# A change to a kernel

A Trainium2 kernel in raw Bass. Each change is traced through the code before it is run; then its result is given, and at the end why.

## The inputs

The reference program's inputs, by name, type and shape:

~~~text
x: float32 [32, 128, 128]
ctx_512: float32 [32, 128, 64]
g_xattn: float32 [1]
g_ffn: float32 [1]
L0_xattn_Wq: float32 [128, 1024]
L0_xattn_Wk: float32 [64, 1024]
L0_xattn_Wv: float32 [64, 1024]
L0_xattn_Wo: float32 [1024, 128]
L0_xattn_bo: float32 [128]
L0_ffn_gate_w: float32 [32, 128]
L0_ffn_gate_bias: float32 [32]
L0_ffn_expert_gate: float32 [32, 64, 128]
L0_ffn_expert_up: float32 [32, 64, 128]
L0_ffn_expert_down: float32 [32, 128, 64]
L0_ffn_shared_gate: float32 [128, 128]
L0_ffn_shared_up: float32 [128, 128]
L0_ffn_shared_down: float32 [128, 128]
~~~

## The kernel

This version passes the check below. Parts that the changes do not touch are left out, as marked.

~~~python
from contextlib import ExitStack
import concourse.bass as bass
from concourse import mybir
F32 = mybir.dt.float32
F32R = mybir.dt.float32r
BF16 = mybir.dt.bfloat16
I32 = mybir.dt.int32
ACT = mybir.ActivationFunctionType
ALU = mybir.AluOpType
AX_X = mybir.AxisListType.X
P = 128
NB = 32
D = 128
HEADS, HD, CD = 16, 64, 64
PAIRS = HEADS // 2
CB = 4
NCH = NB // CB
CT = CB * P
NE, EI = 32, 64
GROUPS, GE = 4, 8
GROUPS_TAKEN = 2
UNITS = NE // 2 + 1
FW = UNITS * P
WCOLS = 3 * FW
WSTEP = WCOLS // NB
SCALE = float(HD) ** -0.5
ROUTED_SCALING = 2.5
EPS = 1e-5
LOWEST, PICKED = -1.0e30, 3.0e38
GUESS_SCALE = 1.36 * 2.0 ** -66
NEWTON_STEPS = 3
RSTD_LEVELS = 3 + 3 * NEWTON_STEPS
RSTD_STEPS = RSTD_LEVELS + 1
ROUTE_STEPS = 48
WARM_UP, GAP_1, GAP_2, GAP_3 = 5, 1, 3, 1
LAG = 4
SLOTS = 6
ROUTE_FROM, ROUTE_PLACES = 2 * 3 + 1, 21
HIDS = 5
UPS = 3
WBC_SLOTS = 4
WBC_GROUPS = (UNITS - 1) // 2
WEIGHTS_AT = 14
X2_AT = 15
LN_AT = {0: range(0, 8), 1: range(8, RSTD_LEVELS)}
AHEAD = 2
STATS_AT = {2: (2,), 3: (3,), 4: (4,), 5: (5,), 6: (6, 7)}
NB_SEAM = (NCH - 2) * CB
SEAM = {4: (1, 4), 5: (4, 9), 6: (9, 15), 7: (15, 21)}
LATE = {NB - 2: 3, NB - 1: 8}
NORM_AT = {(4, 1): ((NB - 1, 0),), (5, 1): ((NB - 1, 1),)}
def build(nc, x, ctx_nat, ctx_t, g_xattn, g_ffn, wq_t, wk_t, wv_t, wo, bo, router_t, router_bias, experts, out):
    with ExitStack() as stack:
        def sb(name, shape, dt=F32):
            return stack.enter_context(nc.sbuf_tensor(name, shape, dt))
        def sem(name):
            return stack.enter_context(nc.semaphore(name))
        def raw(ap):
            return ap.bitcast(F32)
        def flat(ap, n):
            return ap.rearrange({3: "p a b -> p (a b)", 4: "p a b c -> p (a b c)"}[n])
# ... lines 62 to 65 left out
        gates = sb("gates", [P, 2])
        tanh_g = sb("tanh_g", [P, 2])
        bo_bc = sb("bo_bc", [P, D])
        bo_gated = sb("bo_gated", [P, D])
        area = sb("area", [P, 6, 1024])
        wq_pair, wk_diag, wv_diag, wo_pair = (
            area[:, i, :].rearrange("p (h n) -> p h n", h=PAIRS) for i in range(4))
        probs_t = area[:, 0:2, :].rearrange("p a n -> p (a n)").rearrange("p (k h n) -> p k h n", k=4, h=4)
# ... lines 74 to 77 left out
        result, y_t = tokens[:, 2 + HIDS, :], tokens[:, 3 + HIDS, :]
        a_hi = sb("a_hi", [P, PAIRS, P], F32R)
        a_lo = sb("a_lo", [P, PAIRS, P], F32R)
        c_pair = sb("c_pair", [P, PAIRS, D])
        ctx_keys = sb("ctx_keys", [P, CB, 3 * CD])
        u_odd = sb("u_odd", [P, 2, 2, CT])
# ... lines 84 to 109 left out
        x2t = sb("x2t", [P, CT])
        x2t_hi = sb("x2t_hi", [P, 2, CT], F32R)
        x2t_lo = sb("x2t_lo", [P, 2, CT], F32R)
        spare = sb("spare", [P, 2 * CB * NE])
        silu_low, risen = spare[:, 0:CB * NE], spare[:, CB * NE:2 * CB * NE]
        ln_large = spare[:, 0:8 * NB_SEAM].rearrange("p (k n) -> p k n", k=8)
        top_in_group = silu_low.rearrange("p (b g k) -> p b g k", b=CB, g=GROUPS)
        group_score = sb("group_score", [P, CB, GROUPS + 6])
        group_pick = sb("group_pick", [P, CB, 8])
        group_mask = sb("group_mask", [P, CB, GROUPS])
        masked = sb("masked", [P, CB, NE])
        expert_top = sb("expert_top", [P, CB, 8])
        expert_left = sb("expert_left", [P, CB, NE])
        weight = sb("weight", [P, CB, NE])
        weight_inv = sb("weight_inv", [P, CB])
        weight_rows = sb("weight_rows", [NE, CT])
        wbc = sb("wbc", [P, WBC_SLOTS, 2, CT])
        rows_dram = nc.dram_tensor("rows_dram", (NCH, NE, CT), F32, kind="Internal").ap()
        inverse_dram = nc.dram_tensor("inverse_dram", (2, 2, 2 * CT), F32, kind="Internal").ap()
        bank = [stack.enter_context(nc.psum_tensor(f"bank{i}", [P, 512], F32)) for i in range(8)]
        scores_ps, st_ps, u_ps, ut_ps, small_ps = bank[0:2], bank[2:4], bank[4:6], bank[6], bank[7]
        early_ps = ((bank[6:8], bank[4:6]), (bank[0:2], bank[4:6]))
        gate_ps, up_ps, route_ps, y_ps, misc_ps = bank[0:2], bank[2:5], bank[5], bank[6], bank[7]
        x_in = [sem("x_in0"), sem("x_in1")]
        wqk_in, wvo_in, small_in, router_in = sem("wqk_in"), sem("wvo_in"), sem("small_in"), sem("router_in")
        keys_in = [sem(f"keys_in{b}") for b in range(CB)]
        raw_in = [sem(f"raw_in{b}") for b in range(CB)]
        wraw_in = [sem("wraw_in0"), sem("wraw_in1")]
        maxrow_in = [sem("maxrow_in0"), sem("maxrow_in1")]
        result_free = sem("result_free")
        zeroed, const_step, const_ready = sem("zeroed"), sem("const_step"), sem("const_ready")
        neg_zeroed, neg_ready = sem("neg_zeroed"), sem("neg_ready")
        tanh_ready, bo_ready = sem("tanh_ready"), sem("bo_ready")
        fold_done, ahi_ready, alo_ready, c_ready = (
            sem("fold_done"), sem("ahi_ready"), sem("alo_ready"), sem("c_ready"))
        ln_step, xn_ready = [sem("ln_step"), sem("ln2_step")], sem("xn_ready")
        rstd_step, means_kept = [sem("rstd_step"), sem("rstd2_step")], sem("means_kept")
        xt_done, xhi_ready, xlo_ready = sem("xt_done"), sem("xhi_ready"), sem("xlo_ready")
        g_done, ghi_ready, glo_ready = sem("g_done"), sem("ghi_ready"), sem("glo_ready")
        ctxhi_ready, ctx_ready = sem("ctxhi_ready"), sem("ctx_ready")
        warm_ready = sem("warm_ready")
        waits_passed, loads_begun = sem("waits_passed"), sem("loads_begun")
        wsplit_hi, wsplit_ready = sem("wsplit_hi"), sem("wsplit_ready")
        smax_done, max_ready = sem("smax_done"), sem("max_ready")
        maxt_done, maxt_ready = sem("maxt_done"), sem("maxt_ready")
        st_done, exp_ready = sem("st_done"), sem("exp_ready")
# ... lines 156 to 170 left out
        def wait(eng, s, value):
            if isinstance(value, int) and value <= 0:
                return
            eng.wait_ge(s, value)
        x_dram = x.rearrange("b n d -> n b d")
        out_dram = out.rearrange("b n d -> n b d")
        def pairs_of(h):
            return slice(4 * h, 4 * h + 4)
        def rows(q):
            return slice(q * HD, q * HD + HD)
        def in_chunks(eng, body):
            body(0, True, False)
            with eng.Fori(1, NCH - 1) as c:
                body(c, False, False)
            body(NCH - 1, False, True)
        def in_all_chunks(body):
            for c in range(NCH):
                body(c, c % 2, c == 0, c == NCH - 1)
        def halved(half):
            return slice(half * CT // 2, (half + 1) * CT // 2)
        def routed_at(c, u, offset):
            return c + 1 < NCH and u == offset
# ... lines 193 to 197 left out
        def steps_before(c):
            return ROUTE_STEPS * c + (1 if c > 0 else 0)
        block = stack.enter_context(nc.Block())
        @block.sync
        def _(sp):
            def wait_first(s, value):
                wait(sp, s, value)
                sp.sem_inc(loads_begun, 1)
            def load_keys(b, t):
                sp.dma_start(ctx_keys[:, b, :].rearrange("m (k d) -> m k d", d=CD)[:, 0:3:2, :],
                             ctx_nat[:, bass.ds(t, 1), :].broadcast_to([P, 2, CD])).then_inc(keys_in[b], 16)
            def load_raw(b, tokens):
                sp.dma_start(ctx_raw[:, b, :], ctx_t[:, bass.ds(tokens, P)]).then_inc(raw_in[b], 16)
            def load_weights(slot, cols):
                sp.dma_start(w_raw[:, slot, :], experts[:, bass.ds(cols, WSTEP)]).then_inc(wraw_in[slot], 16)
# ... lines 213 to 223 left out
            def store_inverse(t, parity):
                wait_first(inverse_ready, t + 1)
                sp.dma_start(inverse_dram[parity].rearrange("q (p n) -> (q p) n", n=HEADS), inverse[:, parity, :])\
                    .then_inc(inverse_out, 16)
# ... lines 228 to 234 left out
            def load_diag(diag, w, q, arrived):
                sp.dma_start(diag[rows(q), :, q * CD:q * CD + CD],
                             w.rearrange("(p q r) n -> q r p n", q=2, r=HD)[q]).then_inc(arrived, 16)
            sp.dma_start(x_sb[:, 0:CB, :], x_dram[:, 0:CB, :]).then_inc(x_in[0], 16)
            sp.dma_start(wq_pair, wq_t.rearrange("(p r) n -> r p n", r=P)).then_inc(wqk_in, 16)
            sp.wait_ge(zeroed, 2)
            for q in range(2):
                load_diag(wk_diag, wk_t, q, wqk_in)
            load_raw(0, 0)
            for q in range(2):
                load_diag(wv_diag, wv_t, q, wvo_in)
            sp.dma_start(wo_pair, wo.rearrange("(p r) n -> r p n", r=P)).then_inc(wvo_in, 16)
            for n, g in enumerate((g_xattn, g_ffn)):
                sp.dma_start(gates[:, n:n + 1], g.rearrange("(a n) -> a n", a=1).broadcast_to([P, 1]))\
# ... lines 249 to 263 left out
            def attention(c, first, last):
                for b in range(CB):
                    t = CB * c + b
                    if not (last and b == CB - 1):
                        load_max_row(t + 1, (b + 1) % 2, t - 1)
                    if not (first and b == 0):
                        spread_sums(t - 1, (b - 1) % 2)
                    if not last:
                        wait_first(ctx_ready, t + 1)
                        load_raw(b, (t + CB) * P)
                    if not (last and b >= 2):
                        wait_first(wsplit_ready, t + 1)
                        load_weights(b % 2, (t + 2) * WSTEP)
                    if not (last and b > 0):
                        wait_first(u_done, 4 * t)
                        load_keys((b - 1) % CB, t - 1 + CB)
                    if not (first and b == 0):
                        store_inverse(t - 1, (b - 1) % 2)
                        spread_inverse(t - 1, (b - 1) % 2)
            in_chunks(sp, attention)
            def store_rows(c):
                wait_first(wt_ready, c + 1)
                sp.dma_start(rows_dram[bass.ds(c, 1), :, :].rearrange("a e n -> (a e) n"), weight_rows[:])\
                    .then_inc(rows_out, 16)
# ... lines 288 to 298 left out
            def store_result(c):
                wait_first(result_ready, c + 1)
                sp.dma_start(out_dram[:, bass.ds(c * CB, CB), :], result.rearrange("p (b d) -> p b d", b=CB))\
                    .then_inc(result_free, 16)
# ... lines 303 to 331 left out
        def _(pool):
            nc.gpsimd.memset(wk_diag, 0.0).then_inc(zeroed, 1)
            nc.gpsimd.memset(wv_diag, 0.0).then_inc(zeroed, 1)
            nc.gpsimd.memset(ones_col[:], 1.0).then_inc(const_step, 1)
            nc.gpsimd.memset(ident[:], 0.0).then_inc(const_step, 1)
# ... lines 337 to 362 left out
            def add_bias(t, c):
                pool.wait_ge(xn_ready, CB * (c + 1))
                tile = x_sb[:, bass.ds(t, 1), :].rearrange("p a d -> p (a d)")
                nc.gpsimd.tensor_tensor(tile, tile, bo_gated[:], ALU.add).then_inc(bias_added, 1)
# ... lines 367 to 370 left out
            def x2t_low(c, parity):
                pool.wait_ge(x2hi_ready, c + 1)
                nc.gpsimd.tensor_tensor(x2t_lo[:, parity, :], x2t[:], raw(x2t_hi[:, parity, :]), ALU.subtract)\
                    .then_inc(x2lo_ready, 1)
            def attention(c, first, last):
                for b in range(CB):
                    t = CB * c + b
                    split_weights(b % 2, t, 2 * c + b // 2, NB if last else t + CB)
                    add_bias(t, c)
                    if last and b == 2:
                        x2t_low(0, 0)
                    if not last:
                        split_context(b, t + CB, c + 1)
# ... lines 384 to 397 left out
        def _(act):
            def xt_high(i):
                act.wait_ge(xt_done, i + 1)
                wait(act, g_done, 8 * i)
                nc.scalar.activation(xnt_hi[:], ut_ps[:], ACT.Copy).then_inc(xhi_ready, 1)
            def g_high(g, ring, banks=range(4)):
                for j in banks:
                    act.wait_ge(g_done, 4 * g + j + 1)
                    wait(act, st_done, 8 * g - 8)
                    nc.scalar.activation(g_hi[:, ring, 2 * j:2 * j + 2, :],
                                         bank[j][:].rearrange("p (h n) -> p h n", h=2), ACT.Copy)\
                        .then_inc(ghi_ready, 1)
            def max_out(t, parity, loads_before):
                act.wait_ge(maxt_done, t + 1)
                wait(act, maxrow_in[parity], 32 * loads_before)
                nc.scalar.activation(max_t[:, parity, :], small_ps[0:HEADS, 0:P], ACT.Copy).then_inc(maxt_ready, 1)
            def u_out(t, parity, h, q):
                act.wait_ge(u_done, 4 * t + 2 * h + q + 1)
                wait(act, norm_ready[q], t - 1)
                held = slice(0, CD + 1 if q == 0 else P)
                nc.scalar.activation(u_raw[parity][held, q, h, :], u_ps[q][held, :], ACT.Copy).then_inc(u_ready, 1)
            def x2t_out(c, ps=misc_ps):
                act.wait_ge(xt_done, NCH + c + 1)
                wait(act, x2lo_ready, c)
                nc.scalar.activation(x2t[:], ps[:], ACT.Copy).then_inc(x2t_ready, 1)
            def x2t_high(c, parity):
                act.wait_ge(x2t_ready, c + 1)
                wait(act, up_done, UNITS * (c - 1))
                nc.scalar.activation(x2t_hi[:, parity, :], x2t[:], ACT.Copy).then_inc(x2hi_ready, 1)
            def sigmoid_high(c, ps=route_ps):
                act.wait_ge(logits_done, c + 1)
                nc.scalar.activation(ps[:, 3 * CB * NE:4 * CB * NE], ps[:, 0:CB * NE], ACT.Tanh, scale=0.5).then_inc(sig_ready, 1)
            def sigmoid_low(c, ps=route_ps):
                act.wait_ge(route_step, steps_before(c) + 1)
                nc.scalar.activation(silu_low, ps[:, CB * NE:2 * CB * NE], ACT.Silu if c > 0 else ACT.Exp)\
                    .then_inc(sig_ready, 1)
            for i in range(2):
                act.wait_ge(fold_done, i + 1)
                half = slice(4 * i, 4 * i + 4)
                nc.scalar.activation(a_hi[:, half, :], scores_ps[i][:].rearrange("p (h n) -> p h n", h=4), ACT.Copy,
                                     scale=SCALE).then_inc(ahi_ready, 1)
            xt_high(0)
            act.wait_ge(small_in, 16 * 3)
            nc.scalar.activation(tanh_g[:], gates[:], ACT.Tanh).then_inc(tanh_ready, 1)
            act.wait_ge(tanh_ready, 1)
            nc.scalar.activation(bo_gated[:], bo_bc[:], ACT.Copy, scale=tanh_g[:, 0:1]).then_inc(bo_ready, 1)
            g_high(0, 0)
            for i in range(2):
                act.wait_ge(fold_done, i + 3)
                nc.scalar.activation(c_pair[:, 4 * i:4 * i + 4, :], u_ps[i][:].rearrange("p (h n) -> p h n", h=4),
                                     ACT.Copy, scale=tanh_g[:, 0:1]).then_inc(c_ready, 1)
            g_high(1, 1, range(3))
            max_out(0, 0, 0)
            g_high(1, 1, range(3, 4))
            def exp_of(t, h, q):
                k = 2 * h + q
                act.wait_ge(st_done, 4 * t + k + 1)
                wait(act, u_done, 4 * t + k - 3)
                nc.scalar.activation(probs_t[:, k, :, :], st_ps[q][:].rearrange("p (h n) -> p h n", h=4), ACT.Exp)\
                    .then_inc(exp_ready, 1)
            def attention(c, first, last):
                for b in range(CB):
                    t = CB * c + b
                    exp_of(t, 0, 0)
                    exp_of(t, 0, 1)
                    if not (last and b == CB - 1):
                        max_out(t + 1, (b + 1) % 2, 2 * c + (b - 1) // 2 + 1)
                    if not (first and b == 0):
                        for q in range(2):
                            u_out(t - 1, (b - 1) % 2, 1, q)
                    if last and b == CB - 1:
                        x2t_out(1, scores_ps[1])
                    if not last and b == 1:
                        xt_high(c + 1)
                    if last and b == 1:
                        x2t_high(0, 0)
                    exp_of(t, 1, 0)
                    exp_of(t, 1, 1)
                    if last and b == 1:
                        sigmoid_high(0, ut_ps)
                    u_out(t, b % 2, 0, 0)
                    if b % 2 == 1 and not last:
                        g_high(2 * c + 2 + b // 2, b // 2)
                    u_out(t, b % 2, 0, 1)
                    if last and b == 0:
                        x2t_out(0, ut_ps)
                    if last and b == 1:
                        sigmoid_low(0, ut_ps)
            def weights_out(c, ps=misc_ps):
                act.wait_ge(wt_done, c + 1)
                wait(act, rows_out, 16 * c)
                nc.scalar.activation(weight_rows[:], ps[0:NE, :], ACT.Copy).then_inc(wt_ready, 1)
            in_chunks(act, attention)
            for q in range(2):
                u_out(NB - 1, (NB - 1) % 2, 1, q)
            weights_out(0, y_ps)
            def hidden_high(c, u):
                act.wait_ge(hid_ready, UNITS * c + u + 1)
                wait(act, down_done, free_of(SLOTS, c, u))
                nc.scalar.activation(hid_hi[:, u % SLOTS, :], hid[:, u % HIDS, :], ACT.Copy).then_inc(hidhi_ready, 1)
            def y_out(c, cols=slice(0, CT)):
                act.wait_ge(down_done, UNITS * (c + 1))
                nc.scalar.activation(y_t[:, cols], y_ps[:, cols], ACT.Copy).then_inc(yt_ready, 1)
            def experts_of(c, parity, first, last):
                for u in range(UNITS):
                    act.wait_ge(gate_done, UNITS * c + u + 1)
                    if u == 2:
                        act.wait_ge(hid_ready, UNITS * c + 1)
                    else:
                        wait(act, gated_ready, (UNITS - 1) * c + (u - 2 if u > 0 else 0))
                    nc.scalar.activation(silu_g[:, u % 2, :], gate_ps[u % 2][:], ACT.Silu).then_inc(silu_ready, 1)
                    if u >= 2:
# ... lines 510 to 530 left out
        def _(dve):
            def wait_first(s, value):
                dve.wait_ge(s, value)
                dve.sem_inc(waits_passed, 1)
            def tile_of(t):
                return x_sb[:, bass.ds(t, 1), :].rearrange("p a d -> p (a d)")
# ... lines 537 to 543 left out
            def batch_stats(t, b):
                wait_first(x2_ready, t + 1)
                nc.vector.bn_stats(bn6[:, 1, b, :], tile_of(t)).then_inc(ln_step[1], 1)
            def batch_mean(t, b):
                wait_first(ln_step[1], 2 * t + 1)
                nc.vector.bn_aggr(mean_var_now[:, b, :], bn6[:, 1, b, :]).then_inc(ln_step[1], 1)
            def keep_means(t):
                wait_first(ln_step[1], 2 * t + 2 * CB)
                nc.vector.tensor_copy(mean_var[:, 1, bass.ds(t, CB), :], mean_var_now[:]).then_inc(means_kept, 1)
            def rstd_level(which, n, batches, level):
                width = batches.stop - batches.start
                scratch = ln_small if width <= 2 * CB else ln_large
                v, w, bits, first_guess, odd_guess, even_guess, square, product = (
                    scratch[:, k, 0:width] for k in range(8))
                variance, base, stepped = mean_var[:, which, batches, 1], RSTD_STEPS * n, rstd_step[which]
                i, newton_op = divmod(level - 3, 3)
                if level == 0:
                    if which:
                        dve.wait_ge(means_kept, batches.stop // CB)
                    else:
                        dve.wait_ge(ln_step[0], 2 * batches.stop)
                    nc.vector.tensor_scalar(v, variance, EPS, None, ALU.add).then_inc(stepped, 1)
                    nc.vector.tensor_scalar(w, variance, EPS, -0.5, ALU.add, ALU.mult).then_inc(stepped, 1)
                elif level == 1:
                    dve.wait_ge(stepped, base + 2)
                    nc.vector.tensor_scalar(bits.bitcast(I32), v.bitcast(I32), 1, 0x7fffffff,
                                            ALU.logical_shift_right, ALU.bitwise_xor).then_inc(stepped, 1)
                elif level == 2:
                    dve.wait_ge(stepped, base + 3)
                    nc.vector.tensor_scalar(first_guess, bits, GUESS_SCALE, None, ALU.mult).then_inc(stepped, 1)
                else:
                    guesses = (first_guess, odd_guess, even_guess, rstd[:, which, batches])
                    dve.wait_ge(stepped, base + level + 1)
                    if newton_op == 0:
                        ins = nc.vector.tensor_tensor(square, guesses[i], guesses[i], ALU.mult)
                    elif newton_op == 1:
                        ins = nc.vector.tensor_tensor(product, square, w, ALU.mult)
                    else:
                        ins = nc.vector.scalar_tensor_tensor(guesses[i + 1], product, 1.5, guesses[i], ALU.add, ALU.mult)
                    ins.then_inc(stepped, 1)
            def apply(which, t):
                for b in range(CB):
# ... lines 586 to 588 left out
            def ln_apply(n, t):
                dve.wait_ge(rstd_step[0], RSTD_STEPS * (n + 1 if isinstance(n, int) and n < AHEAD else AHEAD + 1))
                wait(dve, xt_done, n)
                apply(0, t)
            def ln2_apply(n, t):
                dve.wait_ge(rstd_step[1], RSTD_STEPS * (1 if t < NB_SEAM else 2))
                wait(dve, xt_done, NCH + n)
                apply(1, t)
            def xt_low(i):
                dve.wait_ge(xhi_ready, i + 1)
                nc.vector.tensor_tensor(xnt_lo[:], ut_ps[:], raw(xnt_hi[:]), ALU.subtract).then_inc(xlo_ready, 1)
            def g_low(g, ring, banks=range(4)):
                for j in banks:
                    dve.wait_ge(ghi_ready, 4 * g + j + 1)
                    nc.vector.tensor_tensor(g_lo[:, ring, 2 * j:2 * j + 2, :],
                                            bank[j][:].rearrange("p (h n) -> p h n", h=2),
                                            raw(g_hi[:, ring, 2 * j:2 * j + 2, :]), ALU.subtract)\
                        .then_inc(glo_ready, 1)
            def take_max(t, parity, h, q, ps=scores_ps):
                dve.wait_ge(smax_done, 4 * t + 2 * h + q + 1)
                wait(dve, maxt_done, t - 1)
                first = q * PAIRS + 4 * h
                nc.vector.tensor_reduce(row_max[:, parity, first:first + 4],
                                        ps[q][:].rearrange("p (h m) -> p h m", h=4), AX_X, ALU.max)\
                    .then_inc(max_ready, 1)
            def invert(t, parity):
                dve.wait_ge(sums_in, 32 * t + 32)
                wait(dve, inverse_out, 16 * (t - 1))
                nc.vector.reciprocal(inverse[:, parity, :], sums[:, parity, :]).then_inc(inverse_ready, 1)
            def normalise(t, parity, q):
                dve.wait_ge(inverse_in, 32 * t + 32)
                wait(dve, attn_done, t - 1)
                nc.vector.tensor_tensor(u_t[rows(q), parity, :, :].rearrange("p i n -> p (i n)"),
                                        u_raw[parity][rows(q), q, :, :].rearrange("p h n -> p (h n)"),
                                        inverse_bc[rows(q), :, :].rearrange("p h n -> p (h n)"), ALU.mult)\
                    .then_inc(norm_ready[q], 1)
            def residual(t, projected=small_ps[:, D:2 * D]):
                dve.wait_ge(bias_added, t + 1)
                dve.wait_ge(attn_done, t + 1)
                tile = x_sb[:, bass.ds(t, 1), :].rearrange("p a d -> p (a d)")
                nc.vector.tensor_tensor(tile, projected, tile, ALU.add).then_inc(x2_ready, 1)
            def step(ins):
                ins.then_inc(route_step, 1)
                counted[0] += 1
            def so_far(c, alone=False):
                (wait_first if alone else dve.wait_ge)(route_step, steps_before(c) + counted[0])
            counted = [0]
            routed = [route_ps]
            def quarter(i):
                return routed[0][:, i * CB * NE:(i + 1) * CB * NE]
            def group_top():
                return quarter(1)[:, 0:CB * 8].rearrange("p (b k) -> p b k", k=8)
            def group_left():
                return quarter(1)[:, CB * 8:CB * (8 + GROUPS + 6)].rearrange("p (b k) -> p b k", k=GROUPS + 6)
            def weight_sum(i):
                return quarter(1)[:, CB * 24 + i * CB:CB * 24 + (i + 1) * CB]
            def by_tile(ap):
                return ap.rearrange("p (b e) -> p b e", e=NE)
            def logits_below(c, ps=route_ps):
                counted[0], routed[0] = 0, ps
                dve.wait_ge(sig_ready, 2 * c + 1)
                step(nc.vector.tensor_scalar(quarter(1), quarter(0), -1.0, None, ALU.min))
# ... lines 651 to 657 left out
            def sigmoid_low(c):
                so_far(c)
                step(nc.vector.tensor_tensor(quarter(1), silu_low, quarter(1), ALU.mult))
            def sigmoid_rise(c):
                so_far(c)
                step(nc.vector.tensor_tensor(risen, risen, quarter(1), ALU.subtract))
            def sigmoid_risen(c):
                so_far(c)
                step(nc.vector.scalar_tensor_tensor(risen, quarter(0), -1.0, risen, ALU.is_gt, ALU.mult))
            def scores_of(c):
                so_far(c)
                step(nc.vector.tensor_tensor(quarter(2), quarter(1), risen, ALU.add))
            def choices(c):
                so_far(c)
                step(nc.vector.tensor_tensor(by_tile(quarter(3)), by_tile(quarter(2)),
                                             bias_bc[:].unsqueeze(1).broadcast_to([P, CB, NE]), ALU.add))
            def best_in_groups(c):
                so_far(c, alone=True)
                for i in range(CB):
                    for g in range(GROUPS):
# ... lines 678 to 682 left out
            def best_groups(c):
                so_far(c, alone=True)
                for i in range(CB):
                    step(nc.vector.max(group_top()[:, i, :], group_score[:, i, :]))
            def take_groups(c):
                so_far(c)
                step(nc.vector.tensor_copy(group_pick[:, :, 0:GROUPS_TAKEN], group_top()[:, :, 0:GROUPS_TAKEN]))
            def mark_groups(c):
                so_far(c, alone=True)
                for i in range(CB):
                    step(nc.vector.match_replace(group_left()[:, i, :], group_pick[:, i, :], group_score[:, i, :], PICKED))
            def mask_groups(c):
                so_far(c)
                step(nc.vector.tensor_scalar(group_mask[:], group_left()[:, :, 0:GROUPS], PICKED, None, ALU.is_equal))
# ... lines 697 to 702 left out
            def best_experts(c):
                so_far(c, alone=True)
                for i in range(CB):
                    step(nc.vector.max(expert_top[:, i, :], masked[:, i, :]))
            def mark_experts(c):
                so_far(c, alone=True)
                for i in range(CB):
                    step(nc.vector.match_replace(expert_left[:, i, :], expert_top[:, i, :], masked[:, i, :], PICKED))
# ... lines 711 to 714 left out
            def picked_sum(c):
                so_far(c)
                step(nc.vector.tensor_reduce(weight_sum(0), by_tile(quarter(0)), AX_X, ALU.add))
            def picked_guard(c):
                so_far(c)
                step(nc.vector.tensor_scalar(weight_sum(1), weight_sum(0), 1e-20, None, ALU.add))
            def picked_inverse(c):
                so_far(c)
                step(nc.vector.reciprocal(weight_inv[:], weight_sum(1)))
# ... lines 724 to 726 left out
                wait(dve, wt_done, c)
                nc.vector.scalar_tensor_tensor(weight[:], by_tile(quarter(0)), ROUTED_SCALING,
                                               weight_inv[:].unsqueeze(2).broadcast_to([P, CB, NE]),
                                               ALU.mult, ALU.mult).then_inc(weight_ready, 1)
            route_levels = (
                logits_below, sigmoid_high, sigmoid_low, sigmoid_rise, sigmoid_risen, scores_of, choices,
                best_in_groups, group_scores, best_groups, take_groups, mark_groups, mask_groups, mask_experts,
                best_experts, mark_experts, picked_scores, picked_sum, picked_guard, picked_inverse, weights_of)
            def route_chunk_0(a, b):
                for level in route_levels[a:b]:
                    level(0)
            nc.vector.memset(c_pair[:, 0:4, :], 0.0).then_inc(warm_ready, 1)
            nc.vector.memset(raw(neg_ones[:]), 0.0).then_inc(neg_zeroed, 1)
            dve.wait_ge(neg_zeroed, 1)
            for q in range(2):
                nc.vector.memset(raw(neg_ones[q * HD:q * HD + 1, :]), -1.0).then_inc(neg_ready, 1)
            dve.wait_ge(x_in[0], 16)
            chunk_stats(0)
            for level in range(RSTD_LEVELS):
                rstd_level(0, 0, slice(0, CB), level)
            ln_apply(0, 0)
            for i in range(2):
                dve.wait_ge(ahi_ready, i + 1)
                half = slice(4 * i, 4 * i + 4)
                nc.vector.scalar_tensor_tensor(a_lo[:, half, :], scores_ps[i][:].rearrange("p (h n) -> p h n", h=4), SCALE,
                                               raw(a_hi[:, half, :]), ALU.mult, ALU.subtract).then_inc(alo_ready, 1)
            xt_low(0)
            g_low(0, 0)
            for h in range(2):
                for q in range(2):
                    take_max(0, 0, h, q, early_ps[0][h])
            g_low(1, 1)
            for h in range(2):
                for q in range(2):
                    take_max(1, 1, h, q, early_ps[1][h])
            dve.wait_ge(router_in, 32)
            dve.wait_ge(x_in[1], 16)
            dve.wait_ge(const_ready, 6)
            chunk_stats(1)
            def attention(c, first, last):
                for b in range(CB):
                    t = CB * c + b
                    for h in range(2):
                        step_of_chunk = 2 * b + h
                        if not (last and b >= 2):
                            for q in range(2):
                                take_max(t + 2, b % 2, h, q)
                        if h == 0 and not first:
                            batch_stats(t - CB, b)
                        if h == 1:
                            if not (first and b == 0):
                                invert(t - 1, (b - 1) % 2)
                            if not (first and b < 2):
                                normalise(t - 2, b % 2, 1)
                        if step_of_chunk == 2 and first:
                            ln_apply(1, CB)
                        if first:
                            for n in STATS_AT.get(step_of_chunk, ()):
                                chunk_stats(n)
                        if h == 1 and b % 2 == 1 and not last:
                            g_low(2 * c + 2 + b // 2, b // 2)
                        if h == 1:
                            if not (first and b < 3):
                                residual(t - 3)
                            if not first:
                                batch_mean(t - CB, b)
                                if b == CB - 1:
                                    keep_means(t - b - CB)
                        if first:
                            for level in LN_AT.get(step_of_chunk, ()):
                                rstd_level(0, 1, slice(CB, 2 * CB), level)
                        elif not last and step_of_chunk == 1:
                            ln_apply(c + 1, t - b + CB)
                        if last:
                            if step_of_chunk == 0:
                                for level in range(RSTD_LEVELS):
                                    rstd_level(1, 0, slice(0, NB_SEAM), level)
                                ln2_apply(0, 0)
                            if step_of_chunk == 4:
                                ln2_apply(1, CB)
                            if step_of_chunk in SEAM:
                                route_chunk_0(*SEAM[step_of_chunk])
                        if h == 0 and not (first and b < 2):
                            normalise(t - 2, b % 2, 0)
                        if step_of_chunk == 2 and not last:
                            xt_low(c + 1)
                        if step_of_chunk == 3 and last:
                            route_levels[0](0, ut_ps)
                        if first and step_of_chunk == 7:
                            for level in range(RSTD_LEVELS):
                                rstd_level(0, 2, slice(2 * CB, NB), level)
            in_chunks(dve, attention)
            residual(NB - 3)
            normalise(NB - 2, (NB - 2) % 2, 0)
            invert(NB - 1, (NB - 1) % 2)
            normalise(NB - 2, (NB - 2) % 2, 1)
            def levels_at(c, parity, u, place, first, last):
                if first:
                    for t, q in NORM_AT.get((u, place), ()):
                        normalise(t, t % 2, q)
                if first and place == 1:
                    for t, at in LATE.items():
                        if u == at:
                            residual(t, misc_ps[:, 0:D])
# ... lines 831 to 843 left out
                if not last and 0 <= at < places:
                    for level in route_levels[1 + at * levels // places:1 + (at + 1) * levels // places]:
                        level(c + 1)
            def result_of(c, half=None):
                cols, batches = slice(0, CT), slice(CB * c, CB * c + CB)
                if half is not None:
                    cols, batches = halved(half), slice(CB * c + half * CB // 2, CB * c + (half + 1) * CB // 2)
                dve.wait_ge(y_done, c + 1 + (half or 0))
                dve.wait_ge(result_free, 16 * c + 16)
                nc.vector.scalar_tensor_tensor(
                    result[:, cols], (route_ps if half else misc_ps)[:, cols], tanh_g[:, 1:2],
                    x_sb[:, batches, :].rearrange("p b d -> p (b d)"), ALU.mult, ALU.add)\
                    .then_inc(result_ready, 1)
# ... lines 857 to 893 left out
            for i in range(2):
                result_of(NCH - 1, i)
        @block.tensor
        def _(pe):
            def split_product(ps, w, x, start=True, stop=True):
                (wh, wl), (xh, xl) = w, x
                nc.tensor.matmul(ps, wh, xh, start=start, stop=False)
                nc.tensor.matmul(ps, wl, xh, start=False, stop=False)
                return nc.tensor.matmul(ps, wh, xl, start=False, stop=stop)
            def transpose_norm(n, ps):
                pe.wait_ge(xn_ready, CB * n + CB)
                for i in range(CB):
                    ins = nc.tensor.transpose(ps[:, i * P:(i + 1) * P], xn[:, i, :], ident[:])
                ins.then_inc(xt_done, 1)
            def g_project(ring, chunk, bank_free):
                pe.wait_ge(xlo_ready, chunk + 1)
                for j in range(4):
                    s, value = bank_free[j // 2]
                    wait(pe, s, value + j % 2)
                    if j % 2 == 0:
                        pe.wait_ge(alo_ready, j // 2 + 1)
                    for i in range(2):
                        p = 2 * j + i
                        cols = slice(ring * 2 * P, (ring + 1) * 2 * P)
                        ins = split_product(bank[j][:, i * 2 * P:(i + 1) * 2 * P],
                                            (a_hi[:, p, :], a_lo[:, p, :]), (xnt_hi[:, cols], xnt_lo[:, cols]))
                    ins.then_inc(g_done, 1)
            def max_scores(t, b, nth, h, ps=scores_ps):
                pe.wait_ge(ghi_ready, 4 * nth + 2 * h + 2)
                if ps is scores_ps:
                    if b % 2 == 0 and h == 0:
                        pe.wait_ge(glo_ready, 4 * nth + 2)
                    wait(pe, max_ready, 4 * t + 2 * h)
                pe.wait_ge(ctx_ready, t + 1)
                cols = slice((b % 2) * P, (b % 2 + 1) * P)
                for i in range(4):
                    for q in range(2):
                        ins = nc.tensor.matmul(ps[q][:, i * P:(i + 1) * P],
                                               g_hi[rows(q), (b // 2) % 2, 4 * h + i, cols], ctx_hi[rows(q), b % CB, :],
                                               start=True, stop=True)
                        if i == 3:
                            ins.then_inc(smax_done, 1)
            def transpose_max(t, parity):
                pe.wait_ge(max_ready, 4 * t + 4)
                wait(pe, x2_ready, t - 4)
                wait(pe, maxt_ready, t)
                nc.tensor.transpose(small_ps[0:HEADS, 0:P], row_max[:, parity, :], ident[:]).then_inc(maxt_done, 1)
            def scores(t, b, nth, h, loads, projections):
                if h == 0:
# ... lines 943 to 946 left out
                for q in range(2):
                    nc.tensor.matmul(st_ps[q][:], ctx_hi[rows(q), b, :], g_hi[rows(q), b // 2, pairs_of(h), cols],
                                     start=True, stop=False)
                for q in range(2):
                    nc.tensor.matmul(st_ps[q][:], ctx_lo[rows(q), b, :], g_hi[rows(q), b // 2, pairs_of(h), cols],
                                     start=False, stop=False)
                for q in range(2):
                    nc.tensor.matmul(st_ps[q][:], ctx_hi[rows(q), b, :], g_lo[rows(q), b // 2, pairs_of(h), cols],
                                     start=False, stop=False)
                for q in range(2):
                    nc.tensor.matmul(st_ps[q][:], neg_ones[rows(q), :], max_rows[rows(q), b % 2, pairs_of(h), :],
                                     start=False, stop=True).then_inc(st_done, 1)
            def weigh(t, b, h, q, loads):
                k = 2 * h + q
                pe.wait_ge(exp_ready, 4 * t + k + 1)
                wait(pe, u_ready, 4 * t + k - 1)
                if k == 0:
                    pe.wait_ge(keys_in[b], 16 * loads)
                keys = ctx_keys[:, b, 0:CD + 1] if q == 0 else ctx_keys[:, b, CD:3 * CD]
                nc.tensor.matmul(u_ps[q][0:CD + 1 if q == 0 else P, :], keys,
                                 probs_t[:, k, :, :].rearrange("p i n -> p (i n)"), start=True, stop=True).then_inc(u_done, 1)
            def route(c, ps):
                pe.wait_ge(x2t_ready, c + 1)
                for i in range(CB):
                    ins = nc.tensor.matmul(ps[:, i * NE:(i + 1) * NE], x2t[:, i * P:(i + 1) * P], router_w[:],
                                           start=True, stop=True)
                ins.then_inc(logits_done, 1)
            def transpose_weights(c, ps):
                pe.wait_ge(weight_ready, c + 1)
                for i in range(CB):
                    ins = nc.tensor.transpose(ps[0:NE, i * P:(i + 1) * P], weight[:, i, :], ident[:])
                ins.then_inc(wt_done, 1)
            def project_out(t, parity, maxima, ps=small_ps[:, D:2 * D]):
                for q in range(2):
                    pe.wait_ge(norm_ready[q], t + 1)
                pe.wait_ge(maxt_ready, maxima)
                for p in range(PAIRS):
                    ins = nc.tensor.matmul(ps, u_t[:, parity, p, :], c_pair[:, p, :], start=p == 0, stop=p == PAIRS - 1)
                ins.then_inc(attn_done, 1)
            def fold(left, right, banks):
                for i in range(2):
                    for j in range(4):
                        p = 4 * i + j
                        ins = nc.tensor.matmul(banks[i][:, j * P:(j + 1) * P], left[:, p, :], right[:, p, :],
                                               start=True, stop=True)
                    ins.then_inc(fold_done, 1)
            def keep_busy(products, ps=small_ps):
                for _ in range(products):
                    nc.tensor.matmul(ps[:], c_pair[:, 0, :], c_pair[:, 0:4, :], start=True, stop=True)
            pe.wait_ge(warm_ready, 1)
            keep_busy(WARM_UP)
            pe.wait_ge(wqk_in, 16 * 3)
            fold(wq_pair, wk_diag, scores_ps)
            pe.wait_ge(const_ready, 6)
            transpose_norm(0, ut_ps)
            keep_busy(GAP_1)
            g_project(0, 0, ((glo_ready, -2), (glo_ready, -2)))
            pe.wait_ge(wvo_in, 16 * 3)
            fold(wv_diag, wo_pair, u_ps)
            max_scores(0, 0, 0, 0, early_ps[0][0])
            pe.wait_ge(c_ready, 2)
            max_scores(0, 0, 0, 1, early_ps[0][1])
            g_project(1, 0, ((glo_ready, 1), (glo_ready, 3)))
            transpose_max(0, 0)
            pe.wait_ge(maxt_ready, 1)
            pe.wait_ge(glo_ready, 4 + 2)
            max_scores(1, 1, 0, 0, early_ps[1][0])
            max_scores(1, 1, 0, 1, early_ps[1][1])
            keep_busy(GAP_2)
            def attention(c, first, last):
                for b in range(CB):
                    t = CB * c + b
                    started = not (first and b == 0)
                    if started and not (last and b >= 2):
                        max_scores(t + 2, b + 2, 2 * c + (b + 2) // 2, 0)
                    scores(t, b, 2 * c + b // 2, 0, 2 * c + b // 2 + 1,
                           {0: 2 * c + 2, 2: None if last else 2 * c + 3}.get(b))
                    if not started:
                        max_scores(t + 2, b + 2, 2 * c + (b + 2) // 2, 0)
                    if not (last and b == CB - 1):
                        transpose_max(t + 1, (b + 1) % 2)
                    if not started:
                        keep_busy(GAP_3, ut_ps)
                    if started:
                        for q in range(2):
                            weigh(t - 1, (b - 1) % CB, 1, q, c + (b > 0))
                    if b == 1 and not last:
                        transpose_norm(c + 1, ut_ps)
                    if last and b == 1:
                        route(0, ut_ps)
                    if last and b == CB - 1:
                        pe.wait_ge(max_ready, 4 * NB)
                        transpose_norm(c + 2, scores_ps[1])
                    if last and b == CB - 1:
                        pe.wait_ge(x2_ready, t - 3)
                    if not (first and b < 3):
                        project_out(t - 3, (b + 1) % 2, t + 1 if last and b == CB - 1 else t + 2)
                    if not (last and b >= 2):
                        max_scores(t + 2, b + 2, 2 * c + (b + 2) // 2, 1)
                    scores(t, b, 2 * c + b // 2, 1, 2 * c + b // 2 + 1, None)
                    weigh(t, b, 0, 0, c + 1)
                    if last and b == 0:
                        transpose_norm(c + 1, ut_ps)
                    if b % 2 == 1 and not last:
                        g_project(b // 2, c + 1, ((max_ready, 4 * (t + 2) + 3), (exp_ready, 4 * t + 3)))
                    weigh(t, b, 0, 1, c + 1)
            pe.wait_ge(neg_ready, 2)
# ... lines 1054 to 1060 left out
            def weight_halves(kind, u):
                cols = slice(kind * FW + u * P, kind * FW + (u + 1) * P)
                return w_hi[:, cols], w_lo[:, cols]
            x2_halves = [(x2t_hi[:, i, :], x2t_lo[:, i, :]) for i in range(2)]
            def down(c, u):
# ... lines 1066 to 1072 left out
                split_product(y_ps[:], weight_halves(2, u), (hid_hi[:, u % SLOTS, :], hid_lo[:, u % SLOTS, :]),
                              start=u == 0, stop=u == UNITS - 1).then_inc(down_done, 1)
            def transpose_y(c, half=None):
                pe.wait_ge(yt_ready, c + 1 + (half or 0))
                ps = route_ps if half else misc_ps
                for i in range(CB) if half is None else range(half * CB // 2, (half + 1) * CB // 2):
                    ins = nc.tensor.transpose(ps[:, i * P:(i + 1) * P], y_t[:, i * P:(i + 1) * P], ident[:])
                ins.then_inc(y_done, 1)
            def experts_of(c, parity, first, last):
                for u in range(UNITS):
# ... lines 1083 to 1128 left out
def kernel(x, ctx_512, g_xattn, g_ffn, L0_xattn_Wq, L0_xattn_Wk, L0_xattn_Wv, L0_xattn_Wo, L0_xattn_bo,
# ... lines 1130 to 1136 left out
    def up(w, shared):
        return np.concatenate([np.asarray(shared).T, np.asarray(w).reshape(NE * EI, D).T], axis=1)
# ... lines 1139 to 1143 left out
    arrays = {
        "x": lay(x), "ctx_nat": lay(ctx.transpose(1, 0, 2)), "ctx_t": lay(np.tile(ctx.reshape(NB * P, CD).T, (2, 1))),
# ... lines 1146 to 1151 left out
    ins = [nc.dram_tensor(n, a.shape, F32, kind="ExternalInput").ap() for n, a in arrays.items()]
    out = nc.dram_tensor("out", (NB, P, D), F32, kind="ExternalOutput").ap()
    build(nc, *ins, out)
    r = run_bass_kernel_spmd(nc, [arrays], core_ids=[0])
    return r.results[0]["out"]
~~~

## The check

Each version is built for the chip and then run in the instruction-level simulator with its race detector on. The run must end, and the outputs must be finite and agree with the reference within bounds. A version can fail by a data race, a semaphore race, a deadlock, NaN or inf, wrong values, a read of memory that it has not written, or a refusal by the build. The simulator fills memory that was never written with NaN and refuses most reads of bytes that still belong to an earlier tile.

## Change 1, to the kernel above

~~~diff
--- before.py
+++ after.py
@@ -32,7 +32,7 @@
 RSTD_LEVELS = 3 + 3 * NEWTON_STEPS
 RSTD_STEPS = RSTD_LEVELS + 1
 ROUTE_STEPS = 48
-WARM_UP, GAP_1, GAP_2, GAP_3 = 5, 1, 3, 1
+WARM_UP, GAP = 5, 1
 LAG = 4
 SLOTS = 6
 ROUTE_FROM, ROUTE_PLACES = 2 * 3 + 1, 21
@@ -128,6 +128,7 @@
         inverse_dram = nc.dram_tensor("inverse_dram", (2, 2, 2 * CT), F32, kind="Internal").ap()
         bank = [stack.enter_context(nc.psum_tensor(f"bank{i}", [P, 512], F32)) for i in range(8)]
         scores_ps, st_ps, u_ps, ut_ps, small_ps = bank[0:2], bank[2:4], bank[4:6], bank[6], bank[7]
+        fold_ps = (bank[0], bank[2])
         early_ps = ((bank[6:8], bank[4:6]), (bank[0:2], bank[4:6]))
         gate_ps, up_ps, route_ps, y_ps, misc_ps = bank[0:2], bank[2:5], bank[5], bank[6], bank[7]
         x_in = [sem("x_in0"), sem("x_in1")]
@@ -431,24 +432,27 @@
                 act.wait_ge(route_step, steps_before(c) + 1)
                 nc.scalar.activation(silu_low, ps[:, CB * NE:2 * CB * NE], ACT.Silu if c > 0 else ACT.Exp)\
                     .then_inc(sig_ready, 1)
-            for i in range(2):
+            def a_high(i):
                 act.wait_ge(fold_done, i + 1)
                 half = slice(4 * i, 4 * i + 4)
-                nc.scalar.activation(a_hi[:, half, :], scores_ps[i][:].rearrange("p (h n) -> p h n", h=4), ACT.Copy,
+                nc.scalar.activation(a_hi[:, half, :], fold_ps[i][:].rearrange("p (h n) -> p h n", h=4), ACT.Copy,
                                      scale=SCALE).then_inc(ahi_ready, 1)
+            a_high(0)
             xt_high(0)
+            a_high(1)
             act.wait_ge(small_in, 16 * 3)
             nc.scalar.activation(tanh_g[:], gates[:], ACT.Tanh).then_inc(tanh_ready, 1)
             act.wait_ge(tanh_ready, 1)
             nc.scalar.activation(bo_gated[:], bo_bc[:], ACT.Copy, scale=tanh_g[:, 0:1]).then_inc(bo_ready, 1)
             g_high(0, 0)
-            for i in range(2):
-                act.wait_ge(fold_done, i + 3)
-                nc.scalar.activation(c_pair[:, 4 * i:4 * i + 4, :], u_ps[i][:].rearrange("p (h n) -> p h n", h=4),
-                                     ACT.Copy, scale=tanh_g[:, 0:1]).then_inc(c_ready, 1)
             g_high(1, 1, range(3))
             max_out(0, 0, 0)
             g_high(1, 1, range(3, 4))
+            for i in range(2):
+                act.wait_ge(fold_done, i + 3)
+                nc.scalar.activation(c_pair[:, 4 * i:4 * i + 4, :],
+                                     early_ps[0][0][i][:].rearrange("p (h n) -> p h n", h=4),
+                                     ACT.Copy, scale=tanh_g[:, 0:1]).then_inc(c_ready, 1)
             def exp_of(t, h, q):
                 k = 2 * h + q
                 act.wait_ge(st_done, 4 * t + k + 1)
@@ -745,12 +749,14 @@
             for level in range(RSTD_LEVELS):
                 rstd_level(0, 0, slice(0, CB), level)
             ln_apply(0, 0)
-            for i in range(2):
+            def a_low(i):
                 dve.wait_ge(ahi_ready, i + 1)
                 half = slice(4 * i, 4 * i + 4)
-                nc.vector.scalar_tensor_tensor(a_lo[:, half, :], scores_ps[i][:].rearrange("p (h n) -> p h n", h=4), SCALE,
+                nc.vector.scalar_tensor_tensor(a_lo[:, half, :], fold_ps[i][:].rearrange("p (h n) -> p h n", h=4), SCALE,
                                                raw(a_hi[:, half, :]), ALU.mult, ALU.subtract).then_inc(alo_ready, 1)
+            a_low(0)
             xt_low(0)
+            a_low(1)
             g_low(0, 0)
             for h in range(2):
                 for q in range(2):
@@ -774,6 +780,8 @@
                         if h == 0 and not first:
                             batch_stats(t - CB, b)
                         if h == 1:
+                            if first and b >= 2:
+                                normalise(t - 2, b % 2, 0)
                             if not (first and b == 0):
                                 invert(t - 1, (b - 1) % 2)
                             if not (first and b < 2):
@@ -806,7 +814,7 @@
                                 ln2_apply(1, CB)
                             if step_of_chunk in SEAM:
                                 route_chunk_0(*SEAM[step_of_chunk])
-                        if h == 0 and not (first and b < 2):
+                        if h == 0 and not first:
                             normalise(t - 2, b % 2, 0)
                         if step_of_chunk == 2 and not last:
                             xt_low(c + 1)
@@ -983,28 +991,23 @@
                 for p in range(PAIRS):
                     ins = nc.tensor.matmul(ps, u_t[:, parity, p, :], c_pair[:, p, :], start=p == 0, stop=p == PAIRS - 1)
                 ins.then_inc(attn_done, 1)
-            def fold(left, right, banks):
-                for i in range(2):
-                    for j in range(4):
-                        p = 4 * i + j
-                        ins = nc.tensor.matmul(banks[i][:, j * P:(j + 1) * P], left[:, p, :], right[:, p, :],
-                                               start=True, stop=True)
-                    ins.then_inc(fold_done, 1)
-            def keep_busy(products, ps=small_ps):
+            def fold(left, right, i, ps):
+                for j in range(4):
+                    p = 4 * i + j
+                    ins = nc.tensor.matmul(ps[:, j * P:(j + 1) * P], left[:, p, :], right[:, p, :], start=True, stop=True)
+                ins.then_inc(fold_done, 1)
+            def keep_busy(products, weights, ps):
                 for _ in range(products):
-                    nc.tensor.matmul(ps[:], c_pair[:, 0, :], c_pair[:, 0:4, :], start=True, stop=True)
+                    nc.tensor.matmul(ps[:], weights[:, 0, :], weights[:, 0:4, :], start=True, stop=True)
             pe.wait_ge(warm_ready, 1)
-            keep_busy(WARM_UP)
+            keep_busy(WARM_UP, c_pair, small_ps)
             pe.wait_ge(wqk_in, 16 * 3)
-            fold(wq_pair, wk_diag, scores_ps)
+            fold(wq_pair, wk_diag, 0, fold_ps[0])
             pe.wait_ge(const_ready, 6)
             transpose_norm(0, ut_ps)
-            keep_busy(GAP_1)
+            fold(wq_pair, wk_diag, 1, fold_ps[1])
             g_project(0, 0, ((glo_ready, -2), (glo_ready, -2)))
-            pe.wait_ge(wvo_in, 16 * 3)
-            fold(wv_diag, wo_pair, u_ps)
             max_scores(0, 0, 0, 0, early_ps[0][0])
-            pe.wait_ge(c_ready, 2)
             max_scores(0, 0, 0, 1, early_ps[0][1])
             g_project(1, 0, ((glo_ready, 1), (glo_ready, 3)))
             transpose_max(0, 0)
@@ -1012,7 +1015,11 @@
             pe.wait_ge(glo_ready, 4 + 2)
             max_scores(1, 1, 0, 0, early_ps[1][0])
             max_scores(1, 1, 0, 1, early_ps[1][1])
-            keep_busy(GAP_2)
+            pe.wait_ge(wvo_in, 16 * 3)
+            pe.wait_ge(max_ready, 2)
+            for i in range(2):
+                fold(wv_diag, wo_pair, i, early_ps[0][0][i])
+            keep_busy(GAP, wo_pair, st_ps[0])
             def attention(c, first, last):
                 for b in range(CB):
                     t = CB * c + b
@@ -1023,10 +1030,12 @@
                            {0: 2 * c + 2, 2: None if last else 2 * c + 3}.get(b))
                     if not started:
                         max_scores(t + 2, b + 2, 2 * c + (b + 2) // 2, 0)
+                    if not started:
+                        pe.wait_ge(c_ready, 2)
                     if not (last and b == CB - 1):
                         transpose_max(t + 1, (b + 1) % 2)
                     if not started:
-                        keep_busy(GAP_3, ut_ps)
+                        keep_busy(GAP, c_pair, ut_ps)
                     if started:
                         for q in range(2):
                             weigh(t - 1, (b - 1) % CB, 1, q, c + (b > 0))
~~~

### Trace

1. Diff, in order.
- Constants: `GAP_1, GAP_2, GAP_3` = 1, 3, 1 become one `GAP` = 1.
- `fold_ps = (bank[0], bank[2])` is new.
- ACT: `a_high(0)`, `xt_high(0)`, `a_high(1)`. The `c_pair` evacuation moves behind `g_high(1, 1, range(3, 4))` and reads `early_ps[0][0]`, banks 6 and 7.
- DVE: `a_low(0)`, `xt_low(0)`, `a_low(1)`, reading banks 0 and 2.
- DVE, first chunk, b = 2, 3: `normalise(t - 2, b % 2, 0)` moves from the h = 0 part to the start of h = 1's inversions.
- PE: `fold` works one half at a time. Fold 0 of the queries goes to bank 0 and fold 1 to bank 2, after the transpose. The value folds move behind `max_scores(1, ...)`, into banks 6 and 7, with waits `wvo_in` 48 and `max_ready` 2. `keep_busy(GAP, wo_pair, st_ps[0])` replaces the GAP_2 products on `small_ps`.
- PE, t = 0: `c_ready` 2 is waited before `transpose_max(1, 1)`; GAP_3 becomes `keep_busy(GAP, c_pair, ut_ps)`.

2. Query folds. PE writes bank 0 (fold_done 1), then bank 6 by `transpose_norm`, then bank 2 (fold_done 2). ACT waits fold_done 1, xt_done 1, fold_done 2 in that same order. DVE waits ahi_ready 1, xhi_ready 1, ahi_ready 2. No cycle: each ACT wait is on earlier PE work. Could `g_project(0, 0)` overwrite a fold still being read? For j = 0 it waits alo_ready 1, which follows both reads of bank 0. For j = 2 it waits alo_ready 2, which follows both reads of bank 2. Banks 1 and 3 have no earlier user. The halves p = 0..3 and 4..7 match those waits.

3. Early maxima. `max_scores(0, ..., 0, early_ps[0][0])` writes banks 6 and 7. Bank 6 was read by `xt_high(0)` and `xt_low(0)`; `g_project` waited xlo_ready 1, so those reads are over. Bank 7 only held warm-up products of PE itself, whose matmuls complete in order. `max_scores(0, ..., 1)` writes banks 4 and 5, which no longer hold value folds, so the removed early `c_ready` wait protected nothing there.

4. `g_project(1, 0)` waits glo_ready 1, 2, 3, 4 for j = 0..3, one per bank, so group 0's outputs in banks 0..3 have been read. It then fills banks 0..3 with group 1. Their readers are ACT `g_high(1, 1, range(3))` plus `range(3, 4)`, and DVE `g_low(1, 1)`, which brings glo_ready to 5, 6, 7, 8 for banks 0, 1, 2, 3.

5. Next on PE: `transpose_max(0, 0)` waits max_ready 4, so all four maxima of t = 0 are taken; it writes bank 7. PE then waits maxt_ready 1 and glo_ready 6. `max_scores(1, 1, 0, 0)` goes into banks 0 and 1, free at glo_ready 5 and 6. h = 1 goes into banks 4 and 5, free at max_ready 4.

6. Value folds into banks 6 and 7. Bank 6 was read by `take_max(0, 0, 0, 0)`, bank 7 by its q = 1 twin and by `max_out(0, 0, 0)`. max_ready 4 and maxt_ready 1 precede the folds, so `max_ready` 2 is redundant and the writes are ordered. ACT then waits fold_done 3 and 4, the right totals after two query folds. `c_pair` was last read by the warm-up matmuls, which PE completes before its later folds; its write is ordered too. Lines 74 to 77 are left out, so any other view that shares `wv_diag` or `wo_pair` cannot be checked.

7. Now `keep_busy(GAP, wo_pair, st_ps[0])`. `st_ps` is `bank[2:4]`, so the single 512-column matmul with `start=True` overwrites all of bank 2. Bank 2 holds group 1's j = 2 product. Has it been read? ACT's read, `g_high` j = 2, comes before `max_out(0, 0, 0)` on ACT, a strict FIFO, and PE waited maxt_ready 1, so that reader is covered.

8. The DVE reader is `g_low(1, 1)` at j = 2, `nc.vector.tensor_tensor(g_lo[...], bank[j]...)`, whose completion makes glo_ready 7. PE's highest glo_ready wait so far is 4 + 2 = 6. Could another wait imply 7? max_ready 4 comes from the four `take_max(0, ...)` calls, which stand before `g_low(1, 1)` on DVE. maxt_ready 1 depends on max_ready 4 and ACT, and ACT never waits for glo_ready in this stretch. `wvo_in` counts DMAs issued behind `zeroed`, a Pool signal. ghi_ready 4 and ctx_ready 2 are no DVE subtractions in the printed lines; `split_context` is partly left out, but nothing printed ties it to glo_ready. The fold waits `max_ready` 2, not 5, where 5 would have followed `g_low(1, 1)`. Nothing printed therefore orders DVE's read of bank 2 before PE's write to it.

9. Does a later guard help? `scores(0, ..., projections=2)` has its wait partly left out and follows this matmul; a wait there comes after the write. Before the change this filler wrote bank 7, which maxt_ready 1 had freed. The Trainium skill's PSUM page says that a TensorE write and a VectorE access to one bank and quadrant at once raise a collision, and the hardware does not arbitrate. The read could also return filler products instead of G. Eight fold matmuls stand in between and make the overlap less likely in time, but they create no dependency.

10. t = 0 in the loop. After c_ready 2, `transpose_max(1, 1)` writes bank 7 and the filler writes bank 6: both ACT reads of the folds are finished. ACT reaches the `c_pair` copies before `exp_of(0, 0, 0)`, and these need only folds already issued, so no cycle arises.

11. Moved normalise. At t = 2, h = 1, `normalise(0, 0, 0)` runs; ACT's `u_out(2, 0, 0, 0)` needs norm_ready[0] of 1, and DVE's preceding `take_max(4, 0, 1, q)` needs only PE maxima issued before `scores` h = 1. At t = 3 `normalise(1, 1, 0)` runs, and `project_out(0)` needs only the earlier count 1. At t = 4, `normalise(2, 0, 0)` follows in h = 0, so no tile is skipped or doubled: 0, 1, 2, onward. The remaining waits in `spread_inverse` are left out.

12. Weighing. The re-banked folds, the `c_pair` move and the moved normalise close on printed waits. The filler on bank 2 does not: it needs glo_ready 7 and PE has only 6. The forecast is a data race on bank 2 between PE's `keep_busy` write and DVE's `g_low(1, 1)` read, ahead of any wrong value.

Verdict before the run: it fails with a data race (chance of passing: 6 in 100).

### Result

The version failed with a data race.

~~~text
PsumBankConflict: PSUM bank conflict (core 0): PE WRITE(bank2) and the earlier DVE READ(bank2) both use PSUM bank 2, partitions 0-31, and nothing orders them: the earlier instruction is DVE instruction #43 and engine PE is only synchronized with DVE instructions through #42.
Prior Instruction I-3068 : DVE TensorTensor wait:S[ghi_ready]>=7 out=[dt.float32r@halves_set+7168:[[8192, 128], [1, 512]]] in=[dt.float32@bank2_set:[[512, 128], [1, 512]], dt.float32@halves_set+3072:[[8192, 128], [1, 512]]] op=AluOpType.subtract  update:S[glo_ready]++1
Current Instruction I-5633 :  PE Matmult out=[dt.float32@bank2_set:[[512, 128], [1, 512]]] in=[dt.float32@area_set+3072:[[6144, 128], [1, 512]], dt.float32@area_set+3072:[[6144, 128], [1, 128]]] start_tensor_calc=True stop_tensor_calc=True tile_size=(128, 128) tile_position=(0, 0) 
~~~

## Trying a fix

Step 8 found it: PE's filler on bank 2 is ordered through DVE #42, glo_ready 6, while #43, the subtraction waiting for `ghi_ready` 7, still reads the bank. The filler needs glo_ready 7; a wait directly before it leaves the value folds free.

~~~diff
--- before.py
+++ after.py
@@ -1020,4 +1020,5 @@
             for i in range(2):
                 fold(wv_diag, wo_pair, i, early_ps[0][0][i])
+            pe.wait_ge(glo_ready, 4 + 3)
             keep_busy(GAP, wo_pair, st_ps[0])
             def attention(c, first, last):
~~~

The seventh glo_ready increment completes the bank 2 subtraction, and PE now waits for it before the filler. No cycle arises: `g_low(1, 1)` needs ACT copies of products already issued, and the intervening `max_out(0, 0, 0)` needs a transpose already issued. Bank 3 is not touched. The remaining risk is a left-out view sharing `wv_diag` or `wo_pair`, now read later, or a left-out wait of `spread_inverse`. A pass is the likelier outcome. Chance of passing: 85 in 100.

The patched version passed the check.

The run confirms the added wait, though not on a chip. The patch cures the fault: PE writes bank 2 only after the subtraction that ends with `glo_ready` 7, and the filler stays. It gives up the overlap of the filler with that subtraction. Raising the fold's `max_ready` wait from 2 to 5 would also order it, but would hold back the value folds. The moved `normalise` was not tested alone.

## Why change 1 failed

The deciding rule is in the Trainium skill's PSUM page: a TensorE write and a VectorE access to one bank and quadrant need a semaphore between them. Before the change, `keep_busy(GAP_2)` wrote `small_ps`, bank 7, whose last reader `max_out(0, 0, 0)` is covered by `maxt_ready` 1. On a chip an overlap would raise a collision or give DVE wrong data for `g_lo`; this is not run.

The trace in hindsight. The forecast was right, and for the true cause. Step 8 decided it, and step 7 had already cleared the ACT reader of the same bank.

The pass of the patched version, which keeps every edit of the change and adds one wait, agrees with steps 2 to 6, 10 and 11 on the re-banked folds, the moved `c_pair` copies and the moved `normalise`. It also bears on the doubts in steps 6 and 11, which rested on left-out lines (views of `area`, `spread_inverse`); that settles them for the simulator, not for a chip. The doubt in step 8, over `split_context`, is settled by the message, which finds no order past #42.

To carry over. When a matmul's output is moved to another PSUM bank, list the earlier reads and writes of that bank by every other engine. Check that a wait of the PE, direct or through a later instruction or another engine, follows the completion of each. A discarded product is still a write to the bank.
